# A change to a kernel

A Trainium2 kernel in raw Bass. Each change is traced through the code before it is run; then its result is given, and at the end why.

## The inputs

From the reference program:

~~~python
kernel_name = 'mk_decoder_postln_d2_seqx_r8_1349e8'
~~~

The reference program's inputs, by name, type and shape:

~~~text
x: float32 [4, 256, 256]
ctx_1024: float32 [4, 256, 128]
mask_BxS2_bf1: bool [4, 256]
L0_attn_weight_qkv: float32 [768, 256]
L0_attn_weight_out: float32 [256, 256]
L0_xattn_in_proj_w: float32 [256, 128]
L0_xattn_conv_w: float32 [256, 4]
L0_xattn_conv_b: float32 [256]
L0_xattn_x_proj_w: float32 [40, 256]
L0_xattn_dt_proj_w: float32 [256, 8]
L0_xattn_dt_proj_b: float32 [256]
L0_xattn_A_log: float32 [256, 16]
L0_xattn_D: float32 [256]
L0_ffn_Wr: float32 [256, 8]
L0_ffn_br: float32 [8]
L0_ffn_Wd: float32 [8, 256, 16]
L0_ffn_bd: float32 [8, 16]
L0_ffn_Wu: float32 [8, 16, 256]
L0_ffn_bu: float32 [8, 256]
L1_attn_Wq: float32 [256, 256]
L1_attn_Wk: float32 [256, 256]
L1_attn_Wv: float32 [256, 256]
L1_attn_Wo: float32 [256, 256]
L1_xattn_Wq: float32 [256, 2048]
L1_xattn_Wk: float32 [128, 1024]
L1_xattn_Wv: float32 [128, 1024]
L1_xattn_Wo: float32 [2048, 256]
L1_ffn_Wg: float32 [256, 8]
L1_ffn_W1: float32 [8, 256, 352]
L1_ffn_W3: float32 [8, 256, 352]
L1_ffn_W2: float32 [8, 352, 256]
L1_ffn_sw1: float32 [256, 352]
L1_ffn_sw3: float32 [256, 352]
L1_ffn_sw2: float32 [352, 256]
~~~

## The kernel

This version passes the check below. Parts that the changes do not touch are left out, as marked.

~~~python
from contextlib import ExitStack
import numpy as np
import concourse.bass as bass
from concourse import mybir
F32 = mybir.dt.float32
BF16 = mybir.dt.bfloat16
U32 = mybir.dt.uint32
U8 = mybir.dt.uint8
ALU = mybir.AluOpType
ACT = mybir.ActivationFunctionType
AX = mybir.AxisListType
P = 128
B, S, D = 4, 256, 256
T = B * S
NT = T // P
KD = D // P
HEADS, DH = 16, 16
CTX = 128
DI, DS, DC, DR = 256, 16, 4, 8
E, R = 8, 16
XH, XKV, XD = 16, 8, 128
# ... lines 22 to 26 left out
NEG = -1e30
XSCALE = 1.0 / float(np.float32(np.sqrt(XD)))
_LAST = []
def last():
    return _LAST[-1]
# ... lines 32 to 34 left out
    def inc(self, step=1):
        self.n += step
        _LAST[:] = [(self.sem, self.n)]
        return self.sem, step
    def nth(self, i, step=1):
        return self.sem, (i + 1) * step
# ... lines 41 to 43 left out
    def inc(self):
        _LAST[:] = [(self.sem, self.value)]
        return self.sem, 1
class Banks:
    def __init__(self, ctx, nc, name, n):
        self.banks = [ctx.enter_context(nc.psum_tensor(f"{name}{i}", [P, 512], F32)) for i in range(n)]
        self.filled = Signal(ctx, nc, f"{name}_filled")
        self.drained = [Signal(ctx, nc, f"{name}{i}_drained") for i in range(n)]
        self.table, self.used = {}, 0
    def take(self, pe, *use):
        i, k = self.used % len(self.banks), self.used // len(self.banks)
        assert use not in self.table
        self.table[use] = (i, k, self.used)
        self.used += 1
        if k:
            pe.wait_ge(self.drained[i].sem, k)
        return self.banks[i]
    def get(self, eng, *use):
        i, _, n = self.table[use]
        eng.wait_ge(*self.filled.nth(n))
        return self.banks[i]
    def full(self, *use):
        return self.filled.nth(self.table[use][2])
    def drain(self, *use):
        i, k, _ = self.table[use]
        return Drained(self.drained[i].sem, k + 1)
    def empty(self, *use):
        i, k, _ = self.table[use]
        return self.drained[i].sem, k + 1
class Engine:
    def __init__(self, eng):
        self.eng, self.passed = eng, {}
    def wait_ge(self, sem, value):
# ... lines 77 to 97 stand in the diff
        def sb(name, shape, dt=F32):
            return ctx.enter_context(nc.sbuf_tensor(name, shape, dt))
        def signal(name):
            return Signal(ctx, nc, name)
        x_tok = sb("x_tok", [P, NT, D])
        ctx_t = sb("ctx_t", [CTX, T])
# ... lines 104 to 111 left out
        du = sb("du", [P, 2, B, S])
# ... lines 113 to 124 left out
        xx_feat = sb("xx_feat", [P, KD, S])
# ... lines 126 to 131 left out
        b_u = sb("b_u", [E, D])
        spread = sb("spread", [E, P])
        rope = sb("rope", [P, 2, 3, 8])
        g8 = sb("g8", [P, 10, 2, E])
# ... lines 136 to 141 stand in the diff
            def reset():
                at[0] = 0
            def view(shape, dt=F32):
                n = int(np.prod(shape))
                w = n if dt != BF16 else n // 2
                v = t[:, at[0]:at[0] + w]
                at[0] += w
                assert at[0] <= words, (name, at[0])
                if dt != F32:
                    v = v.bitcast(dt)
                if len(shape) > 1:
                    names = "abcd"[:len(shape)]
                    v = v.rearrange(f"p ({' '.join(names)}) -> p {' '.join(names)}",
# ... lines 155 to 177 stand in the diff
        w_o1 = one([KD, D])
        qk_rot = one([2, 2 * D])
        rot_b = one([2 * D])
# ... lines 181 to 190 stand in the diff
        v_aug = one([2, HEADS, 32])
        o_heads, o_norm, o_feat = qk_rot.rearrange("p a (b s) -> p (a b) s", b=2), k_feat, q_feat
        neg_max = one([2, 8])
        o_den = one([2, HEADS])
        one_again()
        w_1 = one([E, KD, HID])
# ... lines 197 to 208 stand in the diff
        qx_feat = two([2, S])
        px = two([NX, 2, S])
        px_t = two([2, 2, S])
        ox_feat = two([2, S])
        x_max = two([NX, 2])
        x_nmax = two([NX, 2])
        x_sum = two([NX, 2])
        x_inv = two([NX, 2])
# ... lines 217 to 222 stand in the diff
        ws_3 = two([KD, HID])
        ws_2 = two([3, D])
        w_g = two([KD, E])
        hs = two([3, 512])
        x5_feat = two([KD, T])
        r8 = two([8, NT, E])
        oh_bf = two([NT, E], BF16)
        tri = two([P], BF16)
        ones = two([P], BF16)
        r1 = two([8, NT])
# ... lines 233 to 238 stand in the diff
        oe = oe[:, :, :, :].rearrange("p a b c -> p (a b c)").rearrange("p (e d) -> p e d", e=E)
        bc_dram = nc.dram_tensor("bc_dram", (2, DS, B, S), F32).ap()
        xd_dram = nc.dram_tensor("xd_dram", (2 * T, D), F32).ap()
        oe_dram = nc.dram_tensor("oe_dram", (T, D), F32).ap()
        psum = Banks(ctx, nc, "psum", 4)
        x_psum = Banks(ctx, nc, "x_psum", 3)
        o_psum = Banks(ctx, nc, "o_psum", 1)
# ... lines 246 to 266 stand in the diff
        def _(eng):
            pe = Engine(eng)
            mm, tr = nc.tensor.matmul, nc.tensor.transpose
            def turn(name, b, tiles, psum=psum):
                ps = psum.take(pe, name, b)
                for k in range(KD):
                    for h in range(2):
                        ins = tr(ps[:, k * S + h * P:k * S + h * P + P], tiles(h, k), ident[:, :])
                ins.then_inc(*psum.filled.inc())
            def project(name, b, feat, w):
                ps = psum.take(pe, name, b)
                for h in range(2):
# ... lines 279 to 291 stand in the diff
                    for k in range(KD):
# ... lines 293 to 321 stand in the diff
                pe.wait_ge(*sg["y_ready"].nth(b))
                ps = psum.take(pe, "yt", b)
                for lt in range(2):
                    for et in range(2):
                        ins = tr(ps[:, lt * DI + et * P:lt * DI + (et + 1) * P], y_sum[:, et, lt * P:(lt + 1) * P],
                                 ident[:, :])
                ins.then_inc(*psum.filled.inc())
                yield
                yield
                yield
            def moe0(b):
                pe.wait_ge(*sg["x2_ready"].nth(2 * b + 1))
                pe.wait_ge(*loaded("ld_moe0"))
# ... lines 335 to 368 left out
            def attn1(b):
# ... lines 370 to 455 left out
            def xattn(b):
# ... lines 457 to 474 left out
                for i in range(XH + 4):
# ... lines 476 to 490 left out
                    if 1 <= i < XH + 1:
# ... lines 492 to 497 left out
                        ins.then_inc(*x_psum.filled.inc())
                    if 3 <= i < XH + 3:
# ... lines 500 to 505 left out
                        ins.then_inc(*x_psum.filled.inc())
                    if i >= 4:
                        h = i - 4
                        pe.wait_ge(*x_psum.empty("pvx", b, h))
                        for qt in range(2):
                            ins = mm(acc[:, qt * D:(qt + 1) * D], ox_feat[:, h % 2, qt * P:(qt + 1) * P], wx_o[:, h, :],
                                     start=(h == 0 and qt == 0), stop=(h == XH - 1), skip_group_check=True)
# ... lines 513 to 519 stand in the diff
            for t in range(0, NT, 2):
                pe.wait_ge(*psum.empty("x5t", t))
            pe.wait_ge(*loaded("ld_shared"))
            ps = psum.take(pe, "route")
# ... lines 524 to 527 left out
            ins.then_inc(*psum.filled.inc())
# ... lines 529 to 583 left out
        def _(eng):
            v = Engine(eng)
            V = nc.vector
            def lk(ins, signal=None):
                ins.then_inc(*(signal or sg["dve_step"]).inc())
                v.wait_ge(*last())
            norms = [0, {}]
            def norm_stats(b, get, k=0):
                get(k)
                v.wait_ge(*last())
                for h in range(2):
                    V.bn_stats(ln_st[:, k, h, :], ln_r[:, k, h, :]).then_inc(*sg["dve_step"].inc())
                v.wait_ge(*last())
                for h in range(2):
                    V.bn_aggr(ln_mv[:, k, h, :], ln_st[:, k, h, :]).then_inc(*sg["dve_step"].inc())
                v.wait_ge(*last())
                V.tensor_scalar(ln_var[:, k, :], ln_mv[:, k, :, 1], EPS, None,
                                ALU.add).then_inc(*sg["var_ready"].inc())
                norms[1][k] = norms[0]
                norms[0] += 1
            def norm_scale(b, done, k=0):
                v.wait_ge(*sg["rstd_ready"].nth(norms[1][k]))
                for h in range(2):
                    V.tensor_scalar(x_tok[:, 2 * b + h, :], ln_r[:, k, h, :], ln_mv[:, k, h, 0:1],
                                    ln_rs[:, k, h:h + 1], ALU.subtract, ALU.mult).then_inc(*done.inc())
                v.wait_ge(*last())
            def add_branch(b, name, *use):
                def get(k):
                    ps = psum.get(v, name, *use)
                    V.tensor_tensor(ln_r[:, k, :, :].rearrange("p a b -> p (a b)"), ps[:, :],
                                    T2(x_tok, b).rearrange("p a b -> p (a b)"),
                                    ALU.add).then_inc(*psum.drain(name, *use).inc())
                return get
            v.wait_ge(*loaded("ld_ssm"))
# ... lines 618 to 624 stand in the diff
                v.wait_ge(*sg["pads_clear"].nth(0))
                if hf:
                    v.wait_ge(*sg["u_ready"].nth(2 * hf - 1))
                for j in range(DC):
                    for et in range(2):
                        o = tmp_a[:, et, :].rearrange("p (b s) -> p b s", b=2)
                        src = x_pad[:, et, :, j:j + S]
                        if j == 0:
                            V.tensor_scalar(o, src, ssm_p[:, et, 0:1], ssm_p[:, et, 4:5], ALU.mult, ALU.add).then_inc(*sg["dve_step"].inc())
# ... lines 634 to 686 stand in the diff
                scanned = {}
                for i in range(DS + 2):
                    if 1 <= i <= DS:
                        k = b * DS + i - 1
                        v.wait_ge(*sg["decay_ready"].nth(2 * k + 1))
                        v.wait_ge(*sg["drive_ready"].nth(k))
                        if k >= NSTATE:
                            v.wait_ge(*added(k - NSTATE))
                        V.tensor_tensor_scan(state[:, k % NSTATE, :, :].rearrange("p e s -> p (e s)"),
                                             decay[:, k % NB, :, :].rearrange("p e s -> p (e s)"),
                                             drive[:, k % NB, :, :].rearrange("p e s -> p (e s)"),
                                             0.0, ALU.mult, ALU.add).then_inc(*sg["decay_used"].inc())
# ... lines 699 to 721 left out
            def first_of_max(g, score, hit, stat, rev, n, signal=None):
                shape = list(g.shape)
# ... lines 724 to 728 left out
            def moe0(b):
                v.wait_ge(*loaded("ld_moe0"))
                v.wait_ge(*loaded("ld_const"))
                G = [g8[:, i, :, :] for i in range(10)]
# ... lines 733 to 765 left out
            def attn1(b):
# ... lines 767 to 775 left out
                    V.tensor_tensor(dst[:, :, :, 0], ps[:, :, :, 0], cos, ALU.mult).then_inc(*sg["dve_step"].inc())
                    V.tensor_tensor(dst[:, :, :, 1], ps[:, :, :, 1], cos, ALU.mult).then_inc(*sg["dve_step"].inc())
                    V.tensor_tensor(tb[:, :, :, 0], ps[:, :, :, 1], nsin, ALU.mult).then_inc(*sg["dve_step"].inc())
# ... lines 779 to 810 left out
                for h in range(2):
                    ps = psum.get(v, "on1", b, h)[:, :].rearrange("p (h c) -> p h c", h=HEADS)
                    if b and not h:
                        v.wait_ge(*psum.full("o1t", b - 1))
# ... lines 815 to 820 left out
                norm_stats(b, add_branch(b, "proj1", b))
                yield
                norm_scale(b, sg["x4_ready"])
# ... lines 824 to 830 stand in the diff
                for i in range(XH + 4):
                    if 3 <= i < XH + 3:
                        h = i - 3
                        ps = x_psum.get(v, "pxt", b, h)
                        if h >= 2:
                            v.wait_ge(*x_psum.full("pvx", b, h - 2))
                        V.tensor_copy(px_t[:, h % 2, :, :].rearrange("p a b -> p (a b)"),
                                      ps[:, :]).then_inc(*x_psum.drain("pxt", b, h).inc())
                    if 2 <= i < XH + 2:
                        h = i - 2
                        j = h % NX
                        v.wait_ge(*sg["sexp_ready"].nth(2 * (b * XH + h) + 1))
# ... lines 843 to 846 left out
                    if 1 <= i < XH + 1:
# ... lines 848 to 850 left out
                        if h >= NX:
                            v.wait_ge(*x_psum.full("pxt", b, h - NX))
                        for qt in range(2):
                            V.tensor_tensor_reduce(px[:, j, qt, :], ps[:, qt * S:(qt + 1) * S], mask_add[:, b, :],
                                                   XSCALE, -3e38, ALU.add, ALU.max, x_max[:, j, qt:qt + 1]
                                                   ).then_inc(*(x_psum.drain("sx", b, h) if qt else sg["dve_step"]).inc())
                        v.wait_ge(*last())
                        V.tensor_scalar(x_nmax[:, j, :], x_max[:, j, :], -1.0, None,
                                        ALU.mult).then_inc(*sg["smax_ready"].inc())
                    yield
                def get(k):
                    ps = o_psum.get(v, "ox", b)
                    V.tensor_tensor(ln_r[:, k, :, :].rearrange("p a b -> p (a b)"), ps[:, :],
                                    T2(x_tok, b).rearrange("p a b -> p (a b)"),
                                    ALU.add).then_inc(*o_psum.drain("ox", b).inc())
# ... lines 866 to 872 stand in the diff
            v.wait_ge(*o_psum.empty("ox", B - 1))
            ps = psum.get(v, "route")
            lg = ps[:, 0:NT * E].rearrange("p (t e) -> p t e", t=NT)
            lk(V.tensor_reduce(Q1[0], lg, AX.X, ALU.max))
            lk(V.tensor_tensor(RR[0], lg, Q1[0].unsqueeze(2).broadcast_to([P, NT, E]), ALU.subtract), psum.drain("route"))
# ... lines 878 to 923 left out
                V.tensor_tensor(e_hid[:, e % 2, 0:2 * P], e_gate[:, 0:2 * P], ps[:, 0:2 * P], ALU.mult).then_inc(*sg["dve_step"].inc())
# ... lines 925 to 936 left out
        def _(eng):
            act = Engine(eng)
            A = nc.scalar.activation
            def copy(dst, src, signal=None):
                return A(dst, src, ACT.Copy).then_inc(*(signal or sg["act_step"]).inc())
            def drain(dst, name, *use, cut=512, ring=psum):
                ps = ring.get(act, name, *use)
                src = ps[:, 0:cut]
                if len(dst.shape) == 3:
                    src = src.rearrange("p (a b) -> p a b", a=dst.shape[1])
                elif len(dst.shape) == 4:
                    src = src.rearrange("p (a b c) -> p a b c", a=dst.shape[1], b=dst.shape[2])
                return copy(dst, src, ring.drain(name, *use))
# ... lines 950 to 995 stand in the diff
                        if k >= NB:
                            act.wait_ge(*sg["decay_used"].nth(k - NB))
                        for et in range(2):
                            A(decay[:, k % NB, et, 1:], delta[:, et, b, 1:], ACT.Exp,
                              scale=a_neg[:, et, n:n + 1]).then_inc(*sg["decay_ready"].inc())
# ... lines 1001 to 1006 stand in the diff
            def moe0(b):
                drain(x_feat[:, :, :], "x2t", b)
                yield
                act.wait_ge(*sg["gate_arg"].nth(b))
                A(g8[:, 1, :, :], g8[:, 0, :, :], ACT.Exp).then_inc(*sg["gate_exp"].inc())
                ps = psum.get(act, "hid0", b)
                A(h_relu[:, :], ps[:, 0:S], ACT.Relu, bias=b_d[:, 0:1]).then_inc(*psum.drain("hid0", b).inc())
                for _ in range(7):
                    yield
            def attn1(b):
                act.wait_ge(*psum.full("hid0", b))
# ... lines 1018 to 1020 left out
                act.wait_ge(*sg["ones_ready"].nth(0))
# ... lines 1022 to 1028 left out
                A(q_feat, ps[:, :].rearrange("p (k s) -> p k s", k=KD), ACT.Copy,
                  scale=float(DH) ** -0.5).then_inc(*psum.drain("q1t", b).inc())
# ... lines 1031 to 1068 left out
            def xattn(b):
# ... lines 1070 to 1076 left out
                for i in range(XH + 4):
                    if i < XH:
                        if i >= 2:
                            act.wait_ge(*x_psum.full("sx", b, i - 2))
                        drain(qx_feat[:, i % 2, :], "qx", b, i, cut=S, ring=x_psum)
                    if 3 <= i < XH + 3:
                        h = i - 3
                        if h >= 2:
                            act.wait_ge(*sg["ox_used"].nth(b * (XH - 1) + h - 2))
                        drain(ox_feat[:, h % 2, :], "pvx", b, h, cut=S, ring=x_psum)
                    if 1 <= i < XH + 1:
                        h = i - 1
                        j = h % NX
                        act.wait_ge(*sg["smax_ready"].nth(b * XH + h))
                        for qt in range(2):
                            A(px[:, j, qt, :], px[:, j, qt, :], ACT.Exp, bias=x_nmax[:, j, qt:qt + 1],
# ... lines 1093 to 1099 stand in the diff
            act.wait_ge(*psum.empty("route"))
            A(r8[:, 1, :, :], r8[:, 0, :, :], ACT.Exp).then_inc(*sg["route_exp"].inc())
            def shared(hf):
                for c, (_, m) in enumerate(HC):
                    ps = psum.get(act, "sh1", hf, c)
                    if hf:
                        act.wait_ge(*psum.full("sh2", 0, 2))
                    A(hs[0:m, c, :], ps[0:m, :], ACT.Silu).then_inc(*psum.drain("sh1", hf, c).inc())
            shared(0)
            shared(1)
            def expert_out(e):
                drain(oe[:, e, :], "e2", e, cut=D)
# ... lines 1112 to 1121 left out
        def _(eng):
            pool = Engine(eng)
            G = nc.gpsimd
            G.memset(x_pad[:, :, :, 0:DC - 1], 0.0).then_inc(*sg["pool_step"].inc())
            G.memset(half_neg[:, :], -0.5).then_inc(*sg["pool_step"].inc())
            G.memset(small[:, :], 0.0).then_inc(*sg["pads_clear"].inc())
            pool.wait_ge(*last())
            norms = [0]
            def root(k=0):
                i = norms[0]
# ... lines 1132 to 1145 stand in the diff
                    if n < DS:
                        pool.wait_ge(*bc_here(k))
                        if k >= NB:
                            pool.wait_ge(*sg["decay_used"].nth(k - NB))
                        G.tensor_tensor(drive[:, k % NB, :, :], du[:, :, b, :],
                                        bc_all[:, k % NBC, 0, :].unsqueeze(1).broadcast_to([P, 2, S]),
                                        ALU.mult).then_inc(*sg["drive_ready"].inc())
                    if n >= 4:
                        k -= 3
                        pool.wait_ge(*sg["seen_ready"].nth(k))
                        if b and n == 4:
                            pool.wait_ge(*psum.full("yt", b - 1))
                        if n > 4:
                            pool.wait_ge(*sg["y_added"].nth(b * (DS - 1) + n - 5))
                        G.tensor_tensor(y_sum[:, :, :], state[:, (k - 1) % NSTATE, :, :] if n == 4 else y_sum[:, :, :],
                                        state[:, k % NSTATE, :, :], ALU.add).then_inc(*sg["y_added"].inc())
                    yield
                yield
                yield
                root(2)
                yield
                yield
            def moe0(b):
                for _ in range(MOE0_STEPS - 2):
                    yield
                root()
# ... lines 1172 to 1177 stand in the diff
                yield
                yield
            def xattn(b):
                for _ in range(XH + 5):
# ... lines 1182 to 1188 stand in the diff
                G.indirect_dma_start(
                    xd_dram, bass.IndirectOffsetOnAxis(ap=slot_u[:, 0, t:t + 1], axis=0), x_tok[:, t, :], None).then_inc(*sg["xd_scattered"].inc(16))
            pool.wait_ge(*sg["oe_stored"].nth(E - 1, 16))
            for t in range(NT):
                G.indirect_dma_start(
                    og[:, t, :], None, oe_dram, bass.IndirectOffsetOnAxis(ap=slot_u[:, 1, t:t + 1], axis=0)).then_inc(*sg["oe_gathered"].inc(16))
# ... lines 1195 to 1197 left out
        def _(eng):
            sp = Engine(eng)
            def load(dst, src, name):
                eng.dma_start(dst, src).then_inc(*sg[name].inc(16))
# ... lines 1202 to 1218 left out
            load(w_u[:, :], a["w_u"], "ld_moe0")
            load(b_u[:, :], a["b_u"], "ld_moe0")
            load(spread[:, :], a["spread"], "ld_moe0")
            load(wx_k, a["wx_k"], "ld_xattn")
# ... lines 1223 to 1236 stand in the diff
                    if k >= NBC:
# ... lines 1238 to 1252 stand in the diff
            sp.wait_ge(*o_psum.empty("ox", B - 1))
            sp.wait_ge(*sg["x5_ready"].nth(2 * B - 1))
            load(w_g, a["w_g"], "ld_shared")
# ... lines 1256 to 1263 left out
            sp.wait_ge(*sg["xd_scattered"].nth(NT - 1, 16))
# ... lines 1265 to 1293 left out
def kernel(**inputs):
# ... lines 1295 to 1306 left out
    arrays = dict(
        x=tiles(x), x_t=tiles(x.T), ctx_t=w["ctx_1024"].reshape(T, CTX).T,
        mask=w["mask_BxS2_bf1"].reshape(T).view(np.uint8),
        w_qkv=tiles(w["L0_attn_weight_qkv"].T), w_o0=tiles(w["L0_attn_weight_out"].T),
        in_pt=w["L0_xattn_in_proj_w"].T,
        x_pt=tiles(np.concatenate([xp[DR:], xp[:DR]], 0).T),
        dt_pt=w["L0_xattn_dt_proj_w"].T,
# ... lines 1314 to 1337 left out
~~~

## The check

Each version is built for the chip and then run in the instruction-level simulator with its race detector on. The run must end, and the outputs must be finite and agree with the reference within bounds. A version can fail by a data race, a semaphore race, a deadlock, NaN or inf, wrong values, a read of memory that it has not written, or a refusal by the build. The simulator fills memory that was never written with NaN and refuses most reads of bytes that still belong to an earlier tile.

## Change 1, to the kernel above

~~~diff
--- before.py
+++ after.py
@@ -77,21 +77,32 @@
         if self.passed.get(id(sem), 0) < value:
             self.eng.wait_ge(sem, value)
             self.passed[id(sem)] = value
-SSM_STEPS, MOE0_STEPS, A_STEPS, X_STEPS = DS + 7, 8, 21, XH + 6
-def run_layers(ssm, moe0, attn1, xattn):
+FRONT_STEPS, ATTN0_STEPS, SSM_STEPS, MOE0_STEPS, A_STEPS, X_STEPS = 6, 8, DS + 7, 8, 21, XH + 6
+def in_turns(*under_way):
+    ticks = 4 * max(steps for _, steps in under_way)
+    done = [0] * len(under_way)
+    for tick in range(1, ticks + 1):
+        for i, (stage, steps) in enumerate(under_way):
+            while done[i] * ticks < tick * steps:
+                next(stage)
+                done[i] += 1
+    for stage, _ in under_way:
+        assert next(stage, None) is None
+def run_layers(ssm_front, attn0, ssm, moe0, attn1, xattn):
     def front(b):
         yield from moe0(b)
         yield from attn1(b)
-    for slot in range(B + 2):
-        under_way = [[stage(slot - lag), steps, 0] for lag, stage, steps in (
+    def last_attn0():
+        for b in range(2, B):
+            yield from attn0(b)
+    in_turns((ssm_front(0), FRONT_STEPS), (attn0(0), ATTN0_STEPS))
+    in_turns((ssm_front(1), FRONT_STEPS), (attn0(1), ATTN0_STEPS), (ssm(0), SSM_STEPS))
+    for slot in range(1, B + 2):
+        under_way = [(stage(slot - lag), steps) for lag, stage, steps in (
             (2, xattn, X_STEPS), (1, front, MOE0_STEPS + A_STEPS), (0, ssm, SSM_STEPS)) if 0 <= slot - lag < B]
-        for turn in range(1, X_STEPS * 4 + 1):
-            for one in under_way:
-                while one[2] * X_STEPS * 4 < turn * one[1]:
-                    next(one[0])
-                    one[2] += 1
-        for stage, steps, _ in under_way:
-            assert next(stage, None) is None
+        if slot == 1:
+            under_way.append((last_attn0(), ATTN0_STEPS * (B - 2)))
+        in_turns(*under_way)
 def decoder(nc, a, out):
     ctx = ExitStack()
     with ctx:
@@ -136,6 +147,10 @@
         w_e_t = sb("w_e_t", [E, S])
         h_relu = sb("h_relu", [P, S])
         h_w = sb("h_w", [P, S])
+        NB, NSTATE = 2, 3
+        decay = sb("decay", [P, NB, 2, S])
+        drive = sb("drive", [P, NB, 2, S])
+        state = sb("state", [P, NSTATE, 2, S])
         def arena(name, words):
             t = sb(name, [P, words])
             at = [0]
@@ -155,23 +170,16 @@
                                     **{c: n for c, n in zip(names, shape)})
                 return v
             return view, reset
-        one, one_again = arena("arena_one", 17456)
+        one, one_again = arena("arena_one", 13872)
         x0_feat = one([KD, T])
         in_pt = one([DI])
         x_pt = one([2, 2 * DS + DR])
         dt_pt = one([DI])[2 * DS:2 * DS + DR, :]
         w_qkv = one([KD, 3 * D])
-        w_o0 = one([KD, D])
-        qkv = one([NT, 3 * D])
         x_pad = one([2, 2, S + DC - 1])
         tmp_a = one([2, 2 * S])
         tmp_b = one([2, 2 * S])
         bcd = one([T])[0:2 * DS + DR, :]
-        s0 = one([2, 4, HEADS, 4])
-        prod0 = one([4, D])
-        s0_stat = one([P])
-        o0_feat = x0_feat
-        o0 = qkv[:, :, 0:D]
         one_again()
         w_qk1 = one([KD, 2 * D])
         w_v1 = one([KD, D])
@@ -181,10 +189,6 @@
         q_feat = one([KD, S])
         k_feat = one([KD, S])
         k_head = one([2, 4, S])
-        NB, NSTATE = 2, 3
-        decay = one([NB, 2, S])
-        drive = one([NB, 2, S])
-        state = one([NSTATE, 2, S])
         p_qk = one([2, 12, P])
         p_t0 = one([2, 4, S])
         p_t1 = one([2, 4, P])
@@ -197,12 +201,14 @@
         w_3 = one([E, KD, HID])
         e_gate = one([3 * P])
         e_hid = one([2, 3 * P])
-        og = one([NT, D])
         two, two_again = arena("arena_two", 18480)
         wx_q = two([KD, XH * XD])
         wx_k = two([XKV * XD])
         wx_v = two([XKV * XD])
         wx_o = two([XH, D])
+        before_xattn = two([7840])
+        two_again()
+        two([(2 * KD * XH // 2 + 2 * XKV + 2 * XH) * XD])
         kx_feat = two([XKV, S])
         vx_tok = two([2, XKV * XD])
         NX = 3
@@ -217,6 +223,12 @@
         mask_add = two([B, S], BF16)
         mask_raw = px_t.rearrange("p a b s -> p (a b s)")[:, 0:T // 4].bitcast(U8)
         mask_any = two([B])
+        qkv = before_xattn[:, 0:NT * 3 * D].rearrange("p (t c) -> p t c", t=NT)
+        before_xattn = before_xattn[:, NT * 3 * D:]
+        w_o0 = before_xattn[:, 0:KD * D].rearrange("p (k c) -> p k c", k=KD)
+        prod0 = before_xattn[:, KD * D:KD * D + 4 * D].rearrange("p (m c) -> p m c", m=4)
+        s0 = before_xattn[:, (KD + 4) * D:(KD + 4) * D + 8 * HEADS].rearrange("p (n h m) -> p n h m", n=2, h=HEADS)
+        s0_stat = before_xattn[:, (KD + 4) * D + 8 * HEADS:][:, 0:2 * HEADS].rearrange("p (n h) -> p n h", n=2)
         two_again()
         w_2 = two([E, 3, D])
         ws_1 = two([KD, HID])
@@ -233,6 +245,7 @@
         dump = two([NT])
         ebase = two([E])
         slot_u = two([2, NT]).bitcast(U32)
+        og = two([NT, D])
         xd_tok, xd_feat, oe = delta, du, u
         xd_tok = xd_tok[:, :, :, :].rearrange("p a b c -> p (a b c)").rearrange("p (e d) -> p e d", e=E)
         xd_feat = xd_feat[:, :, :, :].rearrange("p a b c -> p (a b c)").rearrange("p (k t) -> p k t", k=KD)
@@ -246,21 +259,24 @@
         names = """ld_attn0 ld_ssm ld_const ld_moe0 ld_x ld_rope ld_attn1 ld_xattn ld_w13 ld_w2 ld_shared ld_moe1
             zeroed xd_scattered xd_loaded oe_stored oe_gathered out_stored pe_step act_step dve_step
             pool_step pads_clear final_ready u_ready conv_ready expo_arg softplus_t softplus_w softplus_ln
-            delta_ready a_ready a_exp s0_arg s0_exp o0_ready decay_ready decay_used bc_rows bc_stored drive_ready seen_ready y_added silu_z_ready
+            delta_ready a_ready a_exp s0_arg s0_exp o0_ready decay_ready decay_used bc_stored0 bc_stored1 ld_mask drive_ready seen_ready y_added silu_z_ready
             y_ready x1_ready x2_ready x3_ready x4_ready x5_ready var_ready rstd_ready gate_arg gate_exp
             w_ready qk_ready khead_ready max_ready ones_ready decay_clear smax_ready sexp_ready pn_ready
             ox_used route_exp oh_ready slots_ready""".split()
         sg = {n: signal(n) for n in names}
         bc_loaded = [signal(f"bc_loaded{i}") for i in range(NBC)]
+        def bc_rows(hf):
+            return bc_dram.rearrange("j n b s -> (j n) (b s)")[:, hf * 512:(hf + 1) * 512]
         def bc_here(k):
             return bc_loaded[k % NBC].nth(k // NBC, 16)
         def added(k):
             return sg["y_added"].nth(k // DS * (DS - 1) + max(k % DS - 1, 0))
         block = ctx.enter_context(nc.Block())
-        loads = dict(ld_ssm=5, ld_attn0=3, ld_const=4, ld_x=1, ld_moe0=7, ld_xattn=5, ld_rope=2, ld_attn1=3,
+        loads = dict(ld_ssm=5, ld_attn0=3, ld_const=4, ld_x=1, ld_moe0=7, ld_xattn=4, ld_mask=1, ld_rope=2, ld_attn1=3,
                      ld_w13=2, ld_w2=1, ld_shared=4, ld_moe1=4)
         def loaded(name):
             return sg[name].sem, 16 * loads[name]
+        qkv0_steps = {0: ((0, 1), (), (), ()), 1: ((2, 3), (4, 5), (6,), (7,)), 2: ((), ) * 4, 3: ((), ) * 4}
         def T2(t, b):
             return t[:, 2 * b:2 * b + 2, :]
         @block.tensor
@@ -279,13 +295,30 @@
                     for k in range(KD):
                         ins = mm(ps[:, h * D:(h + 1) * D], feat(h, k), w[:, k, :], start=(k == 0), stop=(k == KD - 1))
                 ins.then_inc(*psum.filled.inc())
-            pe.wait_ge(*loaded("ld_ssm"))
-            for hf in range(2):
+            def ssm_front(hf):
+                cols = slice(hf * 512, (hf + 1) * 512)
+                pe.wait_ge(*loaded("ld_ssm"))
                 for et in range(2):
                     ps = psum.take(pe, "xin", hf, et)
-                    mm(ps[:, :], in_pt[:, et * P:(et + 1) * P], ctx_t[:, hf * 512:(hf + 1) * 512],
-                                 start=True, stop=True).then_inc(*psum.filled.inc())
-            pe.wait_ge(*loaded("ld_attn0"))
+                    mm(ps[:, :], in_pt[:, et * P:(et + 1) * P], ctx_t[:, cols],
+                       start=True, stop=True).then_inc(*psum.filled.inc())
+                yield
+                yield
+                pe.wait_ge(*sg["u_ready"].nth(2 * hf + 1))
+                uf = u[:, :, :, :].rearrange("p e b s -> p e (b s)")
+                ps = psum.take(pe, "bc", hf)
+                for et in range(2):
+                    ins = mm(ps[0:2 * DS + DR, :], x_pt[:, et, :], uf[:, et, cols], start=(et == 0), stop=(et == 1))
+                ins.then_inc(*psum.filled.inc())
+                yield
+                pe.wait_ge(*psum.empty("bc", hf))
+                for et in range(2):
+                    ps = psum.take(pe, "dp", hf, et)
+                    mm(ps[:, :], dt_pt[:, et * P:(et + 1) * P], bcd[2 * DS:2 * DS + DR, cols],
+                       start=True, stop=True).then_inc(*psum.filled.inc())
+                yield
+                yield
+                yield
             def qkv0(t):
                 for name, c0, c1 in (("qk0", 0, 512), ("v0", 512, 768)):
                     ps = psum.take(pe, name, t)
@@ -293,29 +326,21 @@
                         ins = mm(ps[:, 0:c1 - c0], x0_feat[:, k, t * P:(t + 1) * P], w_qkv[:, k, c0:c1],
                                  start=(k == 0), stop=(k == KD - 1))
                     ins.then_inc(*psum.filled.inc())
-            for t in range(NT // 2):
-                qkv0(t)
-            for hf in range(2):
-                cols = slice(hf * 512, (hf + 1) * 512)
-                pe.wait_ge(*sg["u_ready"].nth(2 * hf + 1))
-                uf = u[:, :, :, :].rearrange("p e b s -> p e (b s)")
-                ps = psum.take(pe, "bc", hf)
-                for et in range(2):
-                    ins = mm(ps[0:2 * DS + DR, :], x_pt[:, et, :], uf[:, et, cols], start=(et == 0), stop=(et == 1))
-                ins.then_inc(*psum.filled.inc())
-                pe.wait_ge(*psum.empty("bc", hf))
-                for et in range(2):
-                    ps = psum.take(pe, "dp", hf, et)
-                    mm(ps[:, :], dt_pt[:, et * P:(et + 1) * P], bcd[2 * DS:2 * DS + DR, cols], start=True, stop=True).then_inc(*psum.filled.inc())
-                for t in range(4 + 2 * hf, 6 + 2 * hf):
-                    qkv0(t)
-            pe.wait_ge(*sg["o0_ready"].nth(1))
-            pe.wait_ge(*loaded("ld_const"))
-            for t in range(0, NT, 2):
-                turn("o0t", t, lambda h, k: o0[:, t + h, k * P:(k + 1) * P])
-            for t in range(0, NT, 2):
-                pe.wait_ge(*psum.empty("o0t", t))
-                project("proj0", t // 2, lambda h, k: o0_feat[:, k, (t + h) * P:(t + h + 1) * P], w_o0)
+            def attn0(b):
+                pe.wait_ge(*loaded("ld_attn0"))
+                for i in range(4):
+                    for t in qkv0_steps[b][i]:
+                        qkv0(t)
+                    yield
+                pe.wait_ge(*sg["o0_ready"].nth(b))
+                pe.wait_ge(*loaded("ld_const"))
+                turn("o0t", b, lambda h, k: qkv[:, 2 * b + h, k * P:(k + 1) * P])
+                yield
+                pe.wait_ge(*psum.empty("o0t", b))
+                project("proj0", b, lambda h, k: xx_feat[:, k, h * P:(h + 1) * P], w_o0)
+                yield
+                yield
+                yield
             def ssm(b):
                 for _ in range(DS + 4):
                     yield
@@ -513,7 +538,7 @@
                         ins.then_inc(*(o_psum.filled if h == XH - 1 else sg["ox_used"]).inc())
                     yield
                 yield
-            run_layers(ssm, moe0, attn1, xattn)
+            run_layers(ssm_front, attn0, ssm, moe0, attn1, xattn)
             for t in range(0, NT, 2):
                 pe.wait_ge(*sg["x5_ready"].nth(t + 1))
                 turn("x5t", t, lambda h, k: x_tok[:, t + h, k * P:(k + 1) * P])
@@ -618,7 +643,8 @@
             v.wait_ge(*sg["a_exp"].nth(0))
             V.tensor_scalar(a_neg[:, :, :], ssm_p[:, :, 7:23], -1.0, None, ALU.mult).then_inc(*sg["a_ready"].inc())
             ssm_flat = {n: t[:, :, :, :].rearrange("p e b s -> p e (b s)") for n, t in (("u", u), ("delta", delta), ("du", du))}
-            for hf in range(2):
+            def ssm_front(hf):
+                yield
                 cols = slice(hf * 512, (hf + 1) * 512)
                 v.wait_ge(*psum.empty("xin", hf, 0))
                 v.wait_ge(*psum.empty("xin", hf, 1))
@@ -634,53 +660,63 @@
                         else:
                             V.scalar_tensor_tensor(o, src, ssm_p[:, et, j:j + 1], o, ALU.mult, ALU.add).then_inc(*(sg["conv_ready"] if j == DC - 1 else sg["dve_step"]).inc())
                     v.wait_ge(*last())
+                yield
                 ps = psum.get(v, "bc", hf)
                 lk(V.tensor_copy(bcd[:, cols], ps[0:2 * DS + DR, :]), psum.drain("bc", hf))
+                yield
                 xb = ssm_flat["delta"][:, :, cols]
                 for et in range(2):
                     ps = psum.get(v, "dp", hf, et)
                     V.tensor_scalar(xb[:, et, :], ps[:, :], ssm_p[:, et, 5:6], None, ALU.add).then_inc(*psum.drain("dp", hf, et).inc())
                 v.wait_ge(*last())
                 lk(V.scalar_tensor_tensor(tmp_a[:, :, :], xb, -1.0, xb, ALU.mult, ALU.min), sg["expo_arg"])
+                yield
                 v.wait_ge(*sg["softplus_t"].nth(hf))
                 lk(V.tensor_scalar(tmp_a[:, :, :], tmp_b[:, :, :], 1.0, None, ALU.add), sg["softplus_w"])
+                yield
                 v.wait_ge(*sg["softplus_ln"].nth(hf))
                 lk(V.scalar_tensor_tensor(tmp_a[:, :, :], tmp_a[:, :, :], -1.0, tmp_b[:, :, :], ALU.add, ALU.subtract))
                 lk(V.tensor_tensor(tmp_a[:, :, :], ssm_flat["du"][:, :, cols], tmp_a[:, :, :], ALU.subtract))
                 lk(V.scalar_tensor_tensor(xb, xb, 0.0, tmp_a[:, :, :], ALU.max, ALU.add))
                 lk(V.tensor_tensor(ssm_flat["du"][:, :, cols], xb, ssm_flat["u"][:, :, cols], ALU.mult), sg["delta_ready"])
-            V.memset(s0[:, :, :, :, :], NEG).then_inc(*sg["dve_step"].inc())
-            for t in range(NT):
-                v.wait_ge(*psum.empty("qk0", t))
-                v.wait_ge(*psum.empty("v0", t))
+                yield
             kv = qkv.rearrange("p (m n) c -> p n m c", n=2)
-            v.wait_ge(*last())
-            for n in range(2):
-                for l in range(4):
-                    q = kv[:, n, l, 0:D].unsqueeze(1).broadcast_to([P, l + 1, D])
-                    lk(V.tensor_tensor(prod0[:, 0:l + 1, :], q, kv[:, n, 0:l + 1, D:2 * D], ALU.mult))
-                    lk(V.tensor_reduce(s0[:, n, l, :, 0:l + 1].rearrange("p h m -> p m h"),
-                                       prod0[:, 0:l + 1, :].rearrange("p m (h d) -> p m h d", h=HEADS), AX.X, ALU.add))
-            s0f = s0.rearrange("p n l h m -> p (n l h) m") if len(s0.shape) == 5 else s0
-            lk(V.tensor_reduce(s0_stat, s0f, AX.X, ALU.max))
-            lk(V.tensor_tensor(s0f, s0f, s0_stat.unsqueeze(2).broadcast_to([P, P, 4]), ALU.subtract), sg["s0_arg"])
-            v.wait_ge(*sg["s0_exp"].nth(0))
-            lk(V.tensor_reduce(s0_stat, s0f, AX.X, ALU.add))
-            lk(V.reciprocal(s0_stat, s0_stat))
-            lk(V.tensor_tensor(s0f, s0f, s0_stat.unsqueeze(2).broadcast_to([P, P, 4]), ALU.mult))
-            for n in range(2):
-                for l in range(4):
-                    m = l + 1
+            def attn0(b):
+                m = b + 1
+                yield
+                for t in range(2 * b, 2 * b + 2):
+                    v.wait_ge(*psum.empty("qk0", t))
+                    v.wait_ge(*psum.empty("v0", t))
+                for n in range(2):
+                    q = kv[:, n, b, 0:D].unsqueeze(1).broadcast_to([P, m, D])
+                    lk(V.tensor_tensor(prod0[:, 0:m, :], q, kv[:, n, 0:m, D:2 * D], ALU.mult))
+                    lk(V.tensor_reduce(s0[:, n, :, 0:m].rearrange("p h m -> p m h"),
+                                       prod0[:, 0:m, :].rearrange("p m (h d) -> p m h d", h=HEADS), AX.X, ALU.add))
+                sm = s0[:, :, :, 0:m]
+                wide = s0_stat.unsqueeze(3).broadcast_to([P, 2, HEADS, m])
+                lk(V.tensor_reduce(s0_stat, sm, AX.X, ALU.max))
+                lk(V.tensor_tensor(sm, sm, wide, ALU.subtract), sg["s0_arg"])
+                yield
+                v.wait_ge(*sg["s0_exp"].nth(b))
+                lk(V.tensor_reduce(s0_stat, sm, AX.X, ALU.add))
+                lk(V.reciprocal(s0_stat, s0_stat))
+                lk(V.tensor_tensor(sm, sm, wide, ALU.mult))
+                yield
+                for n in range(2):
                     o = prod0.rearrange("p a b -> p (a b)")[:, 0:D * m].rearrange("p (h d m) -> p h d m", h=HEADS, m=m)
-                    pr = s0[:, n, l, :, 0:m].unsqueeze(2).broadcast_to([P, HEADS, DH, m])
+                    pr = s0[:, n, :, 0:m].unsqueeze(2).broadcast_to([P, HEADS, DH, m])
                     vv = kv[:, n, 0:m, 2 * D:3 * D].rearrange("p m (h d) -> p h d m", h=HEADS)
                     lk(V.tensor_tensor(o, pr, vv, ALU.mult))
-                    lk(V.tensor_reduce(kv[:, n, l, 0:D].rearrange("p (h d) -> p h d", h=HEADS), o, AX.X, ALU.add),
-                       sg["o0_ready"] if l == 3 else None)
-            v.wait_ge(*loaded("ld_x"))
-            for b in range(B):
-                norm_stats(b, add_branch(b, "proj0", b))
-                norm_scale(b, sg["x1_ready"])
+                    lk(V.tensor_reduce(kv[:, n, b, 0:D].rearrange("p (h d) -> p h d", h=HEADS), o, AX.X, ALU.add),
+                       sg["o0_ready"] if n else None)
+                yield
+                yield
+                yield
+                v.wait_ge(*loaded("ld_x"))
+                norm_stats(b, add_branch(b, "proj0", b), 1)
+                yield
+                norm_scale(b, sg["x1_ready"], 1)
+                yield
             def ssm(b):
                 v.wait_ge(*sg["delta_ready"].nth(b // 2))
                 v.wait_ge(*sg["decay_clear"].nth(0))
@@ -824,7 +860,7 @@
                 yield
             def xattn(b):
                 if not b:
-                    v.wait_ge(*loaded("ld_xattn"))
+                    v.wait_ge(*loaded("ld_mask"))
                     lk(V.tensor_scalar(mask_add.rearrange("p b s -> p (b s)"), mask_raw, -NEG, NEG, ALU.mult, ALU.add))
                     lk(V.tensor_reduce(mask_any, mask_raw.rearrange("p (b s) -> p b s", b=B), AX.X, ALU.max))
                 yield
@@ -866,7 +902,7 @@
                 norm_stats(b, get, 1)
                 norm_scale(b, sg["x5_ready"], 1)
                 yield
-            run_layers(ssm, moe0, attn1, xattn)
+            run_layers(ssm_front, attn0, ssm, moe0, attn1, xattn)
             RR = [r8[:, i, :, :] for i in range(8)]
             Q1 = [r1[:, i, :] for i in range(8)]
             v.wait_ge(*loaded("ld_moe1"))
@@ -950,46 +986,48 @@
             act.wait_ge(*loaded("ld_ssm"))
             A(ssm_p[:, :, 7:23], ssm_p[:, :, 7:23], ACT.Exp).then_inc(*sg["a_exp"].inc())
             act.wait_ge(*sg["pads_clear"].nth(0))
-            def xin(hf):
+            def ssm_front(hf):
+                cols = slice(hf * 512, (hf + 1) * 512)
                 for et in range(2):
                     if hf:
                         act.wait_ge(*sg["conv_ready"].nth(1))
                     drain(x_pad[:, et, :, DC - 1:], "xin", hf, et)
-            def silu_u(hf):
+                yield
                 for et in range(2):
                     act.wait_ge(*sg["conv_ready"].nth(2 * hf + et))
-                    A(u[:, et, 2 * hf:2 * hf + 2, :].rearrange("p b s -> p (b s)"), tmp_a[:, et, :], ACT.Silu).then_inc(*sg["u_ready"].inc())
-            def qkv0(t):
-                drain(qkv[:, t, 0:512], "qk0", t)
-                drain(qkv[:, t, 512:768], "v0", t, cut=256)
-            def softplus(hf):
-                cols = slice(hf * 512, (hf + 1) * 512)
+                    A(u[:, et, 2 * hf:2 * hf + 2, :].rearrange("p b s -> p (b s)"), tmp_a[:, et, :],
+                      ACT.Silu).then_inc(*sg["u_ready"].inc())
+                yield
+                yield
+                if hf:
+                    act.wait_ge(*psum.empty("bc", 1))
+                    nc.scalar.dma_start(bc_rows(1), bcd[0:2 * DS, cols]).then_inc(*sg["bc_stored1"].inc(16))
+                yield
                 act.wait_ge(*sg["expo_arg"].nth(hf))
                 A(tmp_b[:, :, :], tmp_a[:, :, :], ACT.Exp).then_inc(*sg["softplus_t"].inc())
+                yield
                 act.wait_ge(*sg["softplus_w"].nth(hf))
-                A(du[:, :, :, :].rearrange("p e b s -> p e (b s)")[:, :, cols], tmp_a[:, :, :], ACT.Ln).then_inc(*sg["softplus_ln"].inc())
-            xin(0)
-            xin(1)
-            for t in range(4):
-                qkv0(t)
-            silu_u(0)
-            qkv0(4)
-            qkv0(5)
-            softplus(0)
-            silu_u(1)
-            qkv0(6)
-            qkv0(7)
-            softplus(1)
-            act.wait_ge(*sg["s0_arg"].nth(0))
-            s0f = s0.rearrange("p n l h m -> p (n l h m)")
-            A(s0f, s0f, ACT.Exp, scale=float(DH) ** -0.5).then_inc(*sg["s0_exp"].inc())
-            for t in range(0, NT, 2):
-                act.wait_ge(*psum.full("v0", NT - 1))
-                drain(o0_feat[:, :, t * P:(t + 2) * P], "o0t", t)
+                A(du[:, :, :, :].rearrange("p e b s -> p e (b s)")[:, :, cols], tmp_a[:, :, :],
+                  ACT.Ln).then_inc(*sg["softplus_ln"].inc())
+                yield
+            def attn0(b):
+                for i in range(4):
+                    for t in qkv0_steps[b][i]:
+                        drain(qkv[:, t, 0:512], "qk0", t)
+                        drain(qkv[:, t, 512:768], "v0", t, cut=256)
+                    if i == 2:
+                        act.wait_ge(*sg["s0_arg"].nth(b))
+                        A(s0[:, :, :, 0:b + 1], s0[:, :, :, 0:b + 1], ACT.Exp,
+                          scale=float(DH) ** -0.5).then_inc(*sg["s0_exp"].inc())
+                    yield
+                if b:
+                    act.wait_ge(*psum.full("proj0", b - 1))
+                drain(xx_feat[:, :, :], "o0t", b)
+                for _ in range(4):
+                    yield
             def ssm(b):
                 act.wait_ge(*sg["a_ready"].nth(0))
                 act.wait_ge(*sg["delta_ready"].nth(b // 2))
-                act.wait_ge(*sg["x1_ready"].nth(NT - 1))
                 for n in range(DS + 2):
                     k = b * DS + n
                     if n < DS:
@@ -1001,6 +1039,7 @@
                     yield
                 if b:
                     act.wait_ge(*sg["y_ready"].nth(b - 1))
+                act.wait_ge(*sg["x1_ready"].nth(2 * b + 1))
                 A(silu_z[:, :, :], T2(x_tok, b), ACT.Silu).then_inc(*sg["silu_z_ready"].inc())
                 for _ in range(5):
                     yield
@@ -1093,7 +1132,7 @@
                               accum_out=x_sum[:, j, qt:qt + 1]).then_inc(*sg["sexp_ready"].inc())
                     yield
                 yield
-            run_layers(ssm, moe0, attn1, xattn)
+            run_layers(ssm_front, attn0, ssm, moe0, attn1, xattn)
             act.wait_ge(*o_psum.empty("ox", B - 1))
             for t in range(0, NT, 2):
                 drain(x5_feat[:, :, t * P:(t + 2) * P], "x5t", t)
@@ -1132,14 +1171,16 @@
                 norms[0] += 1
                 pool.wait_ge(*sg["var_ready"].nth(i))
                 G.tensor_tensor(ln_rs[:, k, :], ln_var[:, k, :], half_neg[:, :], ALU.pow).then_inc(*sg["rstd_ready"].inc())
-            for _ in range(B):
-                root()
-            pool.wait_ge(*sg["x1_ready"].nth(NT - 1))
-            pool.wait_ge(*sg["delta_ready"].nth(1))
-            G.memset(v_aug[:, :, :, DH:], 0.0).then_inc(*sg["pool_step"].inc())
-            pool.wait_ge(*last())
-            G.memset(v_aug[:, :, :, DH:DH + 1], 1.0).then_inc(*sg["ones_ready"].inc())
             G.memset(decay[:, :, :, 0:1], 0.0).then_inc(*sg["decay_clear"].inc())
+            def ssm_front(hf):
+                for _ in range(FRONT_STEPS):
+                    yield
+            def attn0(b):
+                for _ in range(ATTN0_STEPS - 2):
+                    yield
+                root(1)
+                yield
+                yield
             def ssm(b):
                 for n in range(DS + 3):
                     k = b * DS + n
@@ -1172,6 +1213,13 @@
                 yield
                 yield
             def attn1(b):
+                if not b:
+                    pool.wait_ge(*psum.full("v0", NT - 1))
+                    pool.wait_ge(*sg["delta_ready"].nth(1))
+                    pool.wait_ge(*sg["bc_stored1"].nth(0, 16))
+                    G.memset(v_aug[:, :, :, DH:], 0.0).then_inc(*sg["pool_step"].inc())
+                    pool.wait_ge(*last())
+                    G.memset(v_aug[:, :, :, DH:DH + 1], 1.0).then_inc(*sg["ones_ready"].inc())
                 for _ in range(A_STEPS - 2):
                     yield
                 root()
@@ -1182,7 +1230,7 @@
                     yield
                 root(1)
                 yield
-            run_layers(ssm, moe0, attn1, xattn)
+            run_layers(ssm_front, attn0, ssm, moe0, attn1, xattn)
             pool.wait_ge(*sg["slots_ready"].nth(0))
             pool.wait_ge(*sg["zeroed"].nth(0, 16))
             for t in range(NT):
@@ -1223,14 +1271,11 @@
             load(wx_v, a["wx_v"], "ld_xattn")
             load(wx_q, a["wx_q"], "ld_xattn")
             load(wx_o, a["wx_o"], "ld_xattn")
-            load(mask_raw, a["mask"].partition_broadcast(P), "ld_xattn")
             load(rope[:, :, :, :], a["rope"], "ld_rope")
             load(head_of[:, :], a["head_of"], "ld_rope")
             load(xd_dram[0:T, :], a["zeros"], "zeroed")
-            for hf in range(2):
-                sp.wait_ge(*psum.empty("bc", hf))
-                load(bc_dram.rearrange("j n b s -> (j n) (b s)")[:, hf * 512:(hf + 1) * 512],
-                     bcd[0:2 * DS, hf * 512:(hf + 1) * 512], "bc_stored")
+            sp.wait_ge(*psum.empty("bc", 0))
+            load(bc_rows(0), bcd[0:2 * DS, 0:512], "bc_stored0")
             def load_bc(b):
                 for n in range(DS):
                     k = b * DS + n
@@ -1238,15 +1283,19 @@
                         sp.wait_ge(*sg["seen_ready"].nth(k - NBC))
                     eng.dma_start(bc_all[:, k % NBC, :, :], bc_dram[:, n, b, :].partition_broadcast(P)).then_inc(
                         *bc_loaded[k % NBC].inc(16))
-            sp.wait_ge(*sg["bc_stored"].nth(1, 16))
+            sp.wait_ge(*sg["bc_stored0"].nth(0, 16))
             load_bc(0)
-            sp.wait_ge(*sg["x1_ready"].nth(NT - 1))
+            sp.wait_ge(*psum.full("v0", NT - 1))
             sp.wait_ge(*sg["delta_ready"].nth(1))
+            sp.wait_ge(*sg["bc_stored1"].nth(0, 16))
             load(w_qk1, a["w_qk1"], "ld_attn1")
             load(w_v1, a["w_v1"], "ld_attn1")
             load(w_o1, a["w_o1"], "ld_attn1")
-            for b in range(1, B):
-                load_bc(b)
+            load_bc(1)
+            sp.wait_ge(*sg["x1_ready"].nth(NT - 1))
+            load(mask_raw, a["mask"].partition_broadcast(P), "ld_mask")
+            load_bc(2)
+            load_bc(3)
             sp.wait_ge(*sg["x4_ready"].nth(2 * B - 1))
             load(w_1, a["w_1"], "ld_w13")
             load(w_3, a["w_3"], "ld_w13")
~~~

### Trace

1. Hunks in order.
 - `in_turns`/`run_layers`: new stages `ssm_front` (6 steps) and `attn0` (8). Phase 0a runs front(0)+attn0(0), phase 0b runs front(1)+attn0(1)+ssm(0). Slot 1 adds attn0(2) and attn0(3).
 - `decay`, `drive`, `state` become standalone SBUF tensors.
 - Arena one shrinks to 13872 words. `qkv`, `w_o0`, `prod0`, `s0`, `s0_stat` move to arena two, and `og` moves there too.
 - Signals: `bc_stored0`, `bc_stored1`, `ld_mask`; `ld_xattn` goes from 5 to 4.
 - PE, DVE, ACT: the prologue is split into generators; `o0t` lands in `xx_feat`; attn0 norms use k=1.
 - ACT: issues the `bc_rows(1)` store; the `x1_ready` wait moves to `silu_z`.
 - Pool: the four `root()` calls and the waits on `x1_ready` and `delta_ready` are removed. The latter reappears in `attn1(0)`.
 - SP: reordered loads and waits; the mask load is later.

2. Do the arenas fit? Arena one, second layout: 1024+512+512+1024+512+512+512+2048+3072+2048+1024+1024+16+32 = 13872 words, exactly the size. The first layout is 2048+256+80+256+1536+1036+1024+1024+1024 = 8284. In arena two, `before_xattn` is 6144+512+1024+128+32 = 7840 after 10240 words, ending at 18080 of 18480. The skip `(32+16+32)*128` is 10240. The size asserts hold for these layouts.

3. Does the aliasing inside arena two hold? `px_t` starts at word 16384, which is word 6144 of `before_xattn`, so `mask_raw` lies on `w_o0`. SP waits `x1_ready.nth(NT - 1)`, and DVE raises that only after the `proj0` fill for b=3, so PE has read `w_o0`. The xattn tensors start in slot 2, behind PE fills that follow `o0t` and `proj0` of b=3. The overlap closes.

4. Does arena one hold? The weights for attn1 take words 0 to 2048, on `x0_feat`. SP first waits `psum.full("v0", NT - 1)`, `delta_ready.nth(1)` and `bc_stored1`. `p_qk` (6656 to 9728) covers `bcd` (7260 to 8284). The bcd stores finished before the weight loads that attn1's matmuls depend on, so that closes as far as the printed lines go.

5. Is the attn0 arithmetic intact? For b, m = b+1. Tile 2m+n is read through `kv[:, n, m]`, and DVE waits on the drains of tiles 2b and 2b+1. Outputs overwrite only columns 0:D of tile 2b+n, the query of that b. Later b read only columns D:3D of it. The softmax over exactly m entries replaces the padded one. `o0_ready` rises once per b, matching `.nth(b)`. Values agree.

6. Do the norm orders agree? DVE attn0 has yields 1 to 6, `norm_stats` in step 7 and `norm_scale` in step 8. Pool has six yields, then `root(1)` in step 7. Both engines use the same tick rule. `ln_r` slot 1 is shared only with xattn, which starts in slot 2. Closed.

7. Can phase 0a deadlock? There are 32 ticks. PE takes xin (2 banks), then qk0/v0 for two tiles (4 banks); ACT drains xin in tick 1. Front step 3 (`bc`) falls on tick 11 on PE and DVE. The `s0_exp` wait on DVE is at tick 9, and ACT's Exp is also at tick 9. `o0t` is at tick 17, after the DVE step of tick 13. No cycle appears.

8. What replaces the Pool waits before ssm? Removed: `pool.wait_ge(*sg["delta_ready"].nth(1))`. In the new Pool block the path is `decay_clear` memset, front yields, `attn0`, then `ssm(b)`. Its first trip, k=0, executes `pool.wait_ge(*bc_here(k))`, skips the `if k >= NB` wait, and then runs `G.tensor_tensor(drive[...], du[:, :, b, :], ...)`. Does `bc_here(0)` imply that `du` is final?

9. SP's chain for `bc_loaded[0]`: `sp.wait_ge(*psum.empty("bc", 0))`, the store, `bc_stored0`, then the load. `bc` is drained in DVE front step 3. `du` for columns 0:512 is written by ACT's Ln in front step 6 and overwritten by DVE's last front-step-6 instruction, `V.tensor_tensor(ssm_flat["du"][:, :, cols], xb, ...)`, which raises `delta_ready`. So the DMA chain starts well before `du` exists and orders nothing about it.

10. Does Pool's `root(1)` for attn0(0) order it by another route? It waits `var_ready.nth(0)`. On DVE, attn0 step 7 runs when 6*32 < tick*8, i.e. tick 25. Front step 6 runs when 5*32 < tick*6, i.e. tick 27. DVE therefore raises `var_ready` before it issues the `du` write. The order between them is the wrong way round to help.

11. The other wait on the route is for `pads_clear`, Pool's own signal; `decay_clear` is Pool's own signal too, and Pool does not wait for it. Pool `attn0` step 8 waits for nothing. Pool ssm(0) step 1 in phase 0b follows directly. For k=1 the guard `k >= NB` (NB=2) is also false. From k=2 `decay_used.nth(0)` helps, since DVE's scan sits behind its own `delta_ready.nth(b // 2)` wait. So k=0 and k=1 read `du` unordered against DVE's write, and against ACT's Ln.

12. How tight is it in time? After `var_ready` Pool has one small pow, then the k=0 multiply. DVE has still to finish the softplus tail: four instructions over 1024 elements per partition, `delta_ready` on the last. Pool reading first, or during the write, is likely, and no semaphore forbids it on any schedule. The ACT and DVE users are guarded by `delta_ready`; only Pool lost its guard.

13. Remaining: ACT reads of `delta` keep `act.wait_ge(*sg["delta_ready"].nth(b // 2))`, and `silu_z` has `x1_ready.nth(2 * b + 1)`. Pool's memsets of `v_aug` (words 12800 up) lie above the 8284 words of the first layout. `xx_feat` reuse waits on `proj0` of b-1. `ld_mask` counts one load and `ld_xattn` four. The `og` move fits: w_2 6144, the shared weights, hs, x5_feat and the rest stay near 15000 words.

14. Weighing: the space, aliasing and step counts close. The `du` read by Pool at k=0 and k=1 has no happens-before edge to DVE's final write of `du`, because the `delta_ready` wait moved to `attn1(0)`, which comes later. Wrong values or NaN in `drive` would only be the consequence. The forecast is that the race detector reports this pair of accesses first.

Verdict before the run: it fails with a data race (chance of passing: 4 in 100).

### Result

The version failed with a data race.

~~~text
RaceCondition: Single-core race (core 0)
READ(du) without proper synchronization with prior op WRITE(du) which is Activation instruction #13, but this READ is only synchronized with Activation instructions through #12.
Prior Instruction I-4911 : ACT Activation wait:S[softplus_w]>=1 out=[dt.float32@du_set:[[2048, 128], [1024, 2], [1, 512]]] in=[dt.float32@arena_one_set+5212:[[13872, 128], [1, 1024]], 0, 1, 0] func=ActivationFunctionType.Ln  update:S[softplus_ln]++1
Current Instruction I-6251 :  PL TensorTensor wait:S[bc_loaded0]>=16 out=[dt.float32@drive_set:[[1024, 128], [1, 512]]] in=[dt.float32@du_set:[[2048, 128], [1024, 2], [1, 256]], dt.float32@bc_all_set:[[1536, 128], [0, 2], [1, 256]]] op=AluOpType.mult  update:S[drive_ready]++1
~~~

## Trying a fix

Steps 8 to 11 found this fault. The WRITE(du) is ACT's Ln I-4911, raising softplus_ln; the READ(du) is Pool's multiply I-6251, waiting only for bc_loaded0. Pool's ssm(b) must regain a delta_ready wait, matched to its own half of du.

~~~diff
--- before.py
+++ after.py
@@ -1183,4 +1183,5 @@
                 yield
             def ssm(b):
+                pool.wait_ge(*sg["delta_ready"].nth(b // 2))
                 for n in range(DS + 3):
                     k = b * DS + n
~~~

DVE raises delta_ready after waiting on softplus_ln and writing du, so the new wait covers both writers. ssm(0) and ssm(1) need only front(0), finished by DVE in the first phase; ssm(2) and ssm(3) need front(1), finished before slot 2. DVE's front(0) never waits for Pool's ssm, and its front(1) never waits for Pool's ssm(2) or ssm(3), so no cycle appears. No count or space changes. The remaining risk is a second race among the moved buffers or in left-out lines. Chance of passing: 80 in 100.

The patched version passed the check.

The pass confirms that ordering Pool behind `delta_ready` is enough and that no second race or deadlock hid behind the first fault; it was not run on a chip. The patch cures the fault and keeps the staged layout. It gives up no overlap that was sound. For `b` of 1 to 3 its wait repeats order that Pool already has, from `ssm(0)` or from `attn1(0)`. No other printed place needs mending.

## Why change 1 failed

The deciding rule comes from the Trainium skill's overview page: the engines run in parallel, and unsynced access to the same memory is a hazard. In the kernel before the change, Pool waited `pool.wait_ge(*sg["delta_ready"].nth(1))` once before `run_layers`, which covered every trip.

A chip would be exposed too: Pool could multiply an old, logarithm or half-written `du` (not run).

The trace in hindsight. The forecast was right, and its cause is the real one. Steps 8 to 11 decided it. Step 14 is false in "the race detector reports this pair of accesses first", meaning DVE's final write: the message pairs ACT's Ln with Pool's read, an access that steps 9 and 11 had listed. The sums 13872, 8284 and 7840 recount. Step 13's "near 15000 words" rests on HID, which stands in a left-out line; the build settles that it fits. The patched version passed, which settles the deadlock question of step 7 for the patched version. No run showed a second fault.

To carry over. When a prologue is split into interleaved stages and an engine's one-time wait moves into a later stage, check every access, read or write, that now comes before the wait on that engine and relied on it, unless another wait orders it. The first trips of a ring need special care, because guards such as `k >= NB` are still off there.
